# Carrying the second layernorm's mean and scale in the token rows, early slot-table load, and a reordered expert-phase prologue

A Trainium2 kernel in raw Bass, reviewed for correctness before it was run.

## The reference

~~~python
import numpy as np
import jax
import jax.numpy as jnp
def _softmax(x, axis=-1):
    return jax.nn.softmax(x, axis=axis)
def _gelu(x):
    return jax.nn.gelu(x, approximate=True)
def _silu(x):
    return jax.nn.silu(x)
def _sigmoid(x):
    return jax.nn.sigmoid(x)
def _layernorm(x, axis=-1, eps=1e-05):
    m = jnp.mean(x, axis=axis, keepdims=True)
    v = jnp.var(x, axis=axis, keepdims=True)
    return (x - m) / jnp.sqrt(v + eps)
def _scatter_add(tgt, idx, src, axis=0):
    return tgt.at[idx].add(src)
def _segment_sum(src, seg, n):
    return jax.ops.segment_sum(src, seg, n)
kernel_name = 'mk_lm_tower_d1_tok_ids1024_r4_47531c'
def setup_inputs(seed: int=0):
    np.random.seed(seed)
    _w = jnp.asarray
    def _rec_inputs():
        import jax
        import jax.numpy as jnp
        _rk = jax.random.key(seed)
        x = jax.random.randint(jax.random.fold_in(_rk, 1), (32, 128), 0, 12564, jnp.int32)
        return x
    x = _rec_inputs()
    def _L0_tok_setup():
        import jax, jax.numpy as jnp
        import numpy as np
        VOCAB = 50257
        DIM = 256
        PADDING_IDX = 0
        key = jax.random.key(seed)
        k_w, k_ids = jax.random.split(key)
        weight = jax.random.normal(k_w, (VOCAB, DIM), dtype=jnp.float32)
        weight = weight.at[PADDING_IDX].set(0.0)
        input_ids = jax.random.randint(k_ids, (16, 512), 0, VOCAB, dtype=jnp.int64)
        return {'weight': weight, 'input_ids': input_ids}
    _L0_tok_all = _L0_tok_setup()
    _L0_tok_in = {k: v for k, v in _L0_tok_all.items() if k in ('weight',)}
    del _L0_tok_all
    def _L0_attn_setup():
        import jax, jax.numpy as jnp
        import numpy as np
        D_MODEL = 256
        NUM_HEADS = 16
        BATCH = 2
        SEQ = 512
        def _trunc_normal(key, shape, std):
            return jax.random.truncated_normal(key, -3.0, 3.0, shape, dtype=jnp.float32) * std
        key = jax.random.key(seed)
        kx, kq, kk, kv, ko = jax.random.split(key, 5)
        std = (2.0 / (D_MODEL + D_MODEL)) ** 0.5
        return {'X': jax.random.normal(kx, (BATCH, SEQ, D_MODEL), dtype=jnp.float32), 'q_proj': _trunc_normal(kq, (D_MODEL, D_MODEL), std), 'k_proj': _trunc_normal(kk, (D_MODEL, D_MODEL), std), 'v_proj': _trunc_normal(kv, (D_MODEL, D_MODEL), std), 'o_proj': _trunc_normal(ko, (D_MODEL, D_MODEL), std)}
    _L0_attn_all = _L0_attn_setup()
    _L0_attn_in = {k: v for k, v in _L0_attn_all.items() if k in ('q_proj', 'k_proj', 'v_proj', 'o_proj')}
    del _L0_attn_all
    def _L0_ffn_setup():
        import jax, jax.numpy as jnp
        import numpy as np
        CAPACITY_FACTOR = 1.25
        key = jax.random.key(seed)
        k1, k2, k3, k4 = jax.random.split(key, 4)
        B, T, D, F, E = (4, 1024, 256, 1024, 8)
        s = 0.02
        return {'x': jax.random.normal(k1, (B, T, D), dtype=jnp.float32), 'wg': jax.random.normal(k2, (D, E), dtype=jnp.float32) * s, 'W1': jax.random.normal(k3, (E, D, F), dtype=jnp.float32) * s, 'b1': jnp.zeros((E, F), dtype=jnp.float32), 'W2': jax.random.normal(k4, (E, F, D), dtype=jnp.float32) * s, 'b2': jnp.zeros((E, D), dtype=jnp.float32)}
    _L0_ffn_all = _L0_ffn_setup()
    _L0_ffn_in = {k: v for k, v in _L0_ffn_all.items() if k in ('wg', 'W1', 'b1', 'W2', 'b2')}
    del _L0_ffn_all
    return {'x': x, 'L0_tok_weight': _L0_tok_in['weight'], 'L0_attn_q_proj': _L0_attn_in['q_proj'], 'L0_attn_k_proj': _L0_attn_in['k_proj'], 'L0_attn_v_proj': _L0_attn_in['v_proj'], 'L0_attn_o_proj': _L0_attn_in['o_proj'], 'L0_ffn_wg': _L0_ffn_in['wg'], 'L0_ffn_W1': _L0_ffn_in['W1'], 'L0_ffn_b1': _L0_ffn_in['b1'], 'L0_ffn_W2': _L0_ffn_in['W2'], 'L0_ffn_b2': _L0_ffn_in['b2']}
def reference(x, L0_tok_weight, L0_attn_q_proj, L0_attn_k_proj, L0_attn_v_proj, L0_attn_o_proj, L0_ffn_wg, L0_ffn_W1, L0_ffn_b1, L0_ffn_W2, L0_ffn_b2):
    import jax
    import jax.numpy as jnp
    def _L0_tok_ref(weight, input_ids):
        import jax, jax.numpy as jnp
        import numpy as np
        VOCAB = 50257
        DIM = 256
        PADDING_IDX = 0
        return jnp.take(weight, input_ids, axis=0)
    def _L0_attn_ref(X, q_proj, k_proj, v_proj, o_proj):
        import jax, jax.numpy as jnp
        import numpy as np
        D_MODEL = 256
        NUM_HEADS = 16
        BATCH = 2
        SEQ = 512
        def _trunc_normal(key, shape, std):
            return jax.random.truncated_normal(key, -3.0, 3.0, shape, dtype=jnp.float32) * std
        B, S, D = X.shape
        H = NUM_HEADS
        d_k = D // H
        q_w = q_proj.reshape(H, d_k, D)
        k_w = k_proj.reshape(H, d_k, D)
        v_w = v_proj.reshape(H, d_k, D)
        o_w = o_proj.reshape(D, H, d_k).transpose(1, 0, 2)
        q = jnp.einsum('hkd,bsd->bhsk', q_w, X)
        k = jnp.einsum('hkd,bsd->bhsk', k_w, X)
        v = jnp.einsum('hkd,bsd->bhsk', v_w, X)
        scale = 1.0 / jnp.sqrt(jnp.asarray(d_k, dtype=X.dtype))
        scores = jnp.einsum('bhqk,bhsk->bhqs', q, k) * scale
        causal = jnp.tril(jnp.ones((S, S), dtype=bool))
        scores = jnp.where(causal, scores, jnp.asarray(-jnp.inf, dtype=scores.dtype))
        attn = jax.nn.softmax(scores, axis=-1)
        attn_out = jnp.einsum('bhqs,bhsk->bhqk', attn, v)
        return jnp.einsum('hdv,bhsv->bsd', o_w, attn_out)
    def _L0_ffn_ref(x, wg, W1, b1, W2, b2):
        import jax, jax.numpy as jnp
        import numpy as np
        CAPACITY_FACTOR = 1.25
        B, T, D = x.shape
        E = wg.shape[1]
        N = B * T
        capacity = int(N / E * CAPACITY_FACTOR) + 1
        xf = x.reshape(N, D)
        logits = xf @ wg
        scores = jax.nn.softmax(logits, axis=-1)
        top1 = jnp.argmax(scores, axis=-1)
        combine_w = jnp.take_along_axis(scores, top1[:, None], axis=1)[:, 0]
        oh = jax.nn.one_hot(top1, E, dtype=jnp.int32)
        rank = jnp.take_along_axis(jnp.cumsum(oh, axis=0), top1[:, None], axis=1)[:, 0] - 1
        valid = rank < capacity
        trash = E * capacity
        slot = jnp.where(valid, top1 * capacity + rank, trash)
        buf = jnp.zeros((E * capacity + 1, D), dtype=x.dtype).at[slot].set(xf)
        eb = buf[:E * capacity].reshape(E, capacity, D)
        h = jax.nn.gelu(jnp.einsum('ecd,edf->ecf', eb, W1) + b1[:, None, :], approximate=False)
        y = jnp.einsum('ecf,efd->ecd', h, W2) + b2[:, None, :]
        yf = y.reshape(E * capacity, D)
        gathered = yf[jnp.minimum(slot, E * capacity - 1)]
        out_flat = jnp.where(valid[:, None], gathered, 0.0) * combine_w[:, None]
        return out_flat.reshape(B, T, D)
    h = _L0_tok_ref(L0_tok_weight, x)
    h = h + _L0_attn_ref(_layernorm(h, axis=-1), L0_attn_q_proj, L0_attn_k_proj, L0_attn_v_proj, L0_attn_o_proj)
    h = h + _L0_ffn_ref(_layernorm(h, axis=-1), L0_ffn_wg, L0_ffn_W1, L0_ffn_b1, L0_ffn_W2, L0_ffn_b2)
    return h
_drawn_inputs = setup_inputs
def setup_inputs(seed=0):
    import zlib
    import numpy as np
    out = dict(_drawn_inputs(seed))
    spreads = {'L0_ffn_b1': (0.0, 0.8), 'L0_ffn_b2': (0.0, 0.423)}
    factors = {'L0_ffn_W1': 2.767}
    for name, (base, spread) in spreads.items():
        noise = np.random.default_rng([zlib.crc32(name.encode()), seed]).standard_normal(out[name].shape)
        drawn = base * np.exp(spread * noise) if base else spread * noise
        out[name] = jnp.asarray(drawn.astype(out[name].dtype))
    for name, factor in factors.items():
        out[name] = (out[name] * factor).astype(out[name].dtype)
    return out
~~~

## The kernel before

This version passed the check below.

Parts that the change does not touch are left out, as marked.

~~~python
from contextlib import ExitStack
import concourse.bass as bass
from concourse import mybir
P = 128
F32 = mybir.dt.float32
F32R = mybir.dt.float32r
BF16 = mybir.dt.bfloat16
U32 = mybir.dt.uint32
I32 = mybir.dt.int32
ALU = mybir.AluOpType
ACT = mybir.ActivationFunctionType
AX_X = mybir.AxisListType.X
EPS = 1e-5
MASKED = -1e30
RING = 4
UNITS = 8
AHEAD = 6
ROW = 260
class Turn:
    def __init__(self, n, off, period):
        self.n, self.off, self.period = n, off, period
        self.slot = off % period
    def times(self, per, more=0):
        base = per * self.off + more
        return base if isinstance(self.n, int) else self.n * (per * self.period) + base
    def round(self, per, more=0):
        base = per * (self.off // self.period) + more
        return base if isinstance(self.n, int) else self.n * per + base
    def back(self, k):
        return Turn(self.n, self.off - k, self.period)
def wait(engine, semaphore, value):
    if isinstance(value, int) and value <= 0:
        return
    engine.wait_ge(semaphore, value)
def hold(engine, semaphore, value):
    wait(engine, semaphore, value)
    if not isinstance(value, int):
        engine.nop(nofuse=True)
def lm_block(nc, x, table, wq, wk, wv, wo, wg, W1, b1, W2, b2, out):
    NB, S = x.shape
    D = table.shape[1]
    E, _, F = W1.shape
    H, DK = 16, D // 16
    N = NB * S
    CAP = int(N / E * 1.25) + 1
    KC = D // P
    GB = 2
    NG = NB // GB
    GT = GB * S
    QUADS = H // 4
    PARTS = 3
    KS_ROWS = 6 * DK
    SCALE = float(DK) ** -0.5
    NT = 6
    TS = -(-CAP // NT)
    TS += TS % 2
    SL = NT * TS
    NH = SL // 2
    FC = F // P
    NOWHERE = 1 << 20
    assert S == P and TS <= P and NH <= 512
    tab = nc.dram_tensor("token_of_slot", [E * SL, 1], U32)
    rows = nc.dram_tensor("h_rows", [N, ROW], F32)
    qparts = [nc.dram_tensor(f"q_parts{i}", [PARTS, D, GT], BF16) for i in range(RING)]
    kparts = [nc.dram_tensor(f"k_parts{i}", [PARTS, D, GT], BF16) for i in range(RING)]
    outf = out.rearrange("b s d -> (b s) d")
    with ExitStack() as whole:
        def sb_in(scope):
            return lambda name, shape, dt: scope.enter_context(nc.sbuf_tensor(name, shape, dt))
        sb = sb_in(whole)
        def sem(name):
            return whole.enter_context(nc.semaphore(name))
        bank = {n: whole.enter_context(nc.psum_tensor(n, [P, 512], F32))
                for n in ("S0", "S1", "C0", "C1", "PV", "M0", "M1", "M2")}
        bS = [bank["S0"], bank["S1"]]
        bC = [bank["C0"], bank["C1"]]
        bPV, bM0, bM1, bM2 = bank["PV"], bank["M0"], bank["M1"], bank["M2"]
        identf = sb("identf", [P, P], F32)
        raw = [sb(f"w_raw{q}", [P, 2 * KC * F], F32) for q in range(2)]
        b1t = sb("b1t", [P, E * FC], F32)
        halfneg = sb("halfneg", [P, 8], F32)
        d_raw = [sem(f"d_raw{q}") for q in range(2)]
        def load_experts(eng, e, q):
            eng.dma_start(raw[q][:, 0:KC * F].rearrange("p (k f) -> p k f", k=KC),
                          W1[bass.ds(e, 1)].rearrange("a (k p) f -> p (a k) f", p=P)).then_inc(d_raw[q], 16)
            eng.dma_start(raw[q][:, KC * F:].rearrange("p (c d) -> p c d", c=FC),
                          W2[bass.ds(e, 1)].rearrange("a (c p) d -> p (a c) d", p=P)).then_inc(d_raw[q], 16)
        attention_phase(nc, sb_in, sem, locals())
        expert_phase(nc, sb_in, sem, locals())
def attention_phase(nc, sb_in, sem, v):
    x, table, wq, wk, wv, wo, wg, b1 = (v[n] for n in ("x", "table", "wq", "wk", "wv", "wo", "wg", "b1"))
    NB, S, D, E, H, DK, CAP, KC, GB, NG, GT, QUADS = (
        v[n] for n in ("NB", "S", "D", "E", "H", "DK", "CAP", "KC", "GB", "NG", "GT", "QUADS"))
    PARTS, KS_ROWS, SCALE, SL, FC, NOWHERE, N = (
        v[n] for n in ("PARTS", "KS_ROWS", "SCALE", "SL", "FC", "NOWHERE", "N"))
    tab, rows, qparts, kparts, outf = (v[n] for n in ("tab", "rows", "qparts", "kparts", "outf"))
    bS, bC, bPV, bM0, bM1, bM2 = (v[n] for n in ("bS", "bC", "bPV", "bM0", "bM1", "bM2"))
    identf, b1t, halfneg, raw, load_experts = (v[n] for n in ("identf", "b1t", "halfneg", "raw", "load_experts"))
    BIG = float(NOWHERE)
    with ExitStack() as scope:
        sb = sb_in(scope)
        identb = sb("identb", [P, P], BF16)
# ... lines 103 to 139 left out
        on = sb("on", [P, GB, D], F32)
        oth = sb("oth", [P, KC, GT], F32R)
        otl = sb("otl", [P, KC, GT], F32R)
        st2 = sb("st2", [P, GB, 6], F32)
        mv2 = sb("mv2", [P, GB, 2], F32)
        ve2 = sb("ve2", [P, GB], F32)
        rs2 = sb("rs2", [P, GB], F32)
        xn2 = sb("xn2", [P, GB, D], F32)
        x2t = sb("x2t", [P, KC, GT], F32)
        lmax = sb("lmax", [P, GB], F32)
        leq = sb("leq", [P, GB, E], F32)
        first = sb("first", [P, GB], F32)
        oh = sb("oh", [P, GB, E], BF16)
# ... lines 153 to 186 left out
        FIRST = AHEAD + 1
        ROUNDS = (NG - 1 - FIRST) // RING
        AFTER = FIRST + RING * ROUNDS
        LAST = NG + AHEAD
# ... lines 191 to 201 left out
        S_LAG, C_LAG, PV_LAG = UNITS + 4, 2 * UNITS + 7, 3 * UNITS + 1
# ... lines 203 to 211 left out
        def _(sp):
# ... lines 213 to 217 left out
            sp.wait_ge(g_set, 1)
            sp.dma_start(tab[:, :].rearrange("(p n) o -> p (n o)", p=96), nowhere[:, :]).then_inc(d_init, 16)
            sp.wait_ge(v_ones, 1)
            for i in range(RING):
# ... lines 222 to 238 left out
            def step(n, i):
# ... lines 240 to 260 left out
                if g:
                    hold(sp, v_w, g.times(1, 1))
                    hg = h[:, bass.ds(g.times(GB), GB), :]
                    sp.dma_start(rows[bass.ds(g.times(GT), GT), :].rearrange("(b p) c -> p b c", p=P),
                                 hg).then_inc(d_rows, 16)
                    sp.dma_start(outf[bass.ds(g.times(GT), GT), :].rearrange("(b p) c -> p b c", p=P),
                                 hg[:, :, 0:D]).then_inc(d_rows, 16)
            steps(sp, step)
            sp.wait_ge(d_rows, 32 * NG)
            sp.wait_ge(d_tab, 32 * NG)
        @block.gpsimd
        def _(pool):
            pool.memset(identf[:, :], 0.0).then_inc(g_cst, 1)
            pool.memset(nowhere[:, :], NOWHERE).then_inc(g_set, 1)
            pool.memset(maskb[:, :, :], 0.0).then_inc(g_cst, 1)
            pool.memset(trib[:, :], 1.0).then_inc(g_cst, 1)
# ... lines 277 to 285 left out
            def store_slots(g, b):
                hold(pool, v_tid, g.times(1, 1))
                hold(pool, v_pos, g.times(1, 1))
                pool.indirect_dma_start(out=tab[:, :],
                                        out_offset=bass.IndirectOffsetOnAxis(ap=pos[:, b:b + 1], axis=0),
                                        in_=tid[:, b:b + 1], in_offset=None,
                                        bounds_check=E * SL - 1, oob_is_err=False).then_inc(d_tab, 16)
            def gather(g):
                wait(pool, d_g[g % RING], 16 * GB * (g // RING))
# ... lines 295 to 304 left out
            pool.wait_ge(v_ve1, 1)
            pool.tensor_tensor(rs1[:, :], ve1[:, :], halfneg[:, 0:GB], ALU.pow).then_inc(p_rs1, 1)
            for g in gathers[:1]:
                gather(g)
            del gathers[:1]
            pool.wait_ge(d_init, 16)
            def step(n, i):
                for s in range(UNITS):
# ... lines 313 to 320 left out
                    if g and s == 2:
                        wait(pool, a_q2, g.times(1, 1))
                        pool.tensor_tensor(qp[:, 2], qr[:, :, :], qp[:, 1], ALU.subtract).then_inc(p_q3, 1)
                    if g and s == 3:
                        wait(pool, a_k2, g.times(1, 1))
                        pool.tensor_tensor(kp[:, 2], kr[:, :, :], kp[:, 1], ALU.subtract).then_inc(p_k3, 1)
                    g = group(n, i + 1)
                    if g and s == 5:
                        wait(pool, v_ve1, g.times(1, 1))
                        pool.tensor_tensor(rs1[:, :], ve1[:, :], halfneg[:, 0:GB], ALU.pow).then_inc(p_rs1, 1)
                    g = group(n, i - 4)
                    if g and s == 7:
                        wait(pool, v_ve2, g.times(1, 1))
                        pool.tensor_tensor(rs2[:, :], ve2[:, :], halfneg[:, 0:GB], ALU.pow).then_inc(p_rs2, 1)
                    g = group(n, i - 6)
                    if g and s in (4, 6):
                        store_slots(g, s // 5)
                    if isinstance(n, int) and gathers and s in (1, 4, 6):
                        gather(gathers.pop(0))
            steps(pool, step)
# ... lines 341 to 410 left out
        def _(pe):
# ... lines 412 to 431 left out
            pe.wait_ge(g_set, 6)
            def passes(dst, lhs, rhs, last_of=None):
                pairs = [(a, b) for k in range(KC) for a, b in ((0, 0), (0, 1), (1, 0))]
                for m, (a, b) in enumerate(pairs):
# ... lines 436 to 450 left out
            def turn_values(dst, g, b):
# ... lines 452 to 454 left out
                last.then_inc(pe_OT, 1)
            pe.wait_ge(v_xn, 1)
            turn4(bM0, xn).then_inc(pe_T, 1)
            def step(n, i):
                for s in range(UNITS):
                    g, u = shift_unit(n, i, s, S_LAG)
                    if g:
                        if u == 0:
                            wait(pe, d_q[g.slot], g.round(48, 48))
                            wait(pe, d_k[g.slot], g.round(48, 48))
                        dst, b = bS[u % 2], u // QUADS
                        wait(pe, v_mx, g.times(UNITS, u - 1))
# ... lines 467 to 475 left out
                    if g:
                        if u == 0:
                            wait(pe, d_sh[g.slot], g.round(16, 16))
                        b = u // QUADS
                        wait(pe, a_exp, g.times(UNITS, u - 1))
# ... lines 481 to 487 left out
                    if g and s == 2:
                        wait(pe, v_h1, g.times(1))
                        wait(pe, a_V, g.times(1, 4) if group(n, i - 1) else NG)
                        turn_values(bM1, g, 1)
                    if g and s == 3:
# ... lines 493 to 508 left out
                    if g and s == 7:
                        wait(pe, v_xn, g.times(1, 1))
                        wait(pe, v_qr, g.times(1))
                        wait(pe, v_on, g.back(4).times(GB, 1))
                        turn4(bM0, xn).then_inc(pe_T, 1)
                    g = group(n, i - 2)
                    if g and s == 4:
                        wait(pe, v_mx, g.times(UNITS, UNITS))
                        wait(pe, a_k1, g.times(1, 3) if group(n, i) else NG)
                        wait(pe, v_kr, g.times(1, 3) if group(n, i) else NG)
                        wait(pe, v_base, g.back(4).times(1, 2))
                        pe.transpose(bM2[0:GB * H, 0:S], mx[g.slot][:, :, :].rearrange("p h b -> p (h b)"), identf[:, :]).then_inc(pe_mT, 1)
# ... lines 521 to 530 left out
                    if g and s == 5:
                        wait(pe, v_xn2, g.times(1, 1))
                        wait(pe, v_base, g.times(1, 1))
                        wait(pe, a_nm, g.times(1, 4) if group(n, i - 2) else NG)
                        turn4(bM2, xn2).then_inc(pe_x2T, 1)
                    if g and s == 6:
                        wait(pe, a_x2t, g.times(1, 1))
                        for b in range(GB):
                            for k in range(KC):
                                last = pe.matmul(bM2[:, b * E:(b + 1) * E], x2t[:, k, b * S:(b + 1) * S],
                                                 wgs[:, k, :], start=(k == 0), stop=(k == KC - 1))
                        last.then_inc(pe_lg, 1)
                    g = group(n, i - 6)
                    if g and s == 0:
                        wait(pe, v_oh, g.times(1, 1))
                        wait(pe, v_dl, g.times(1, 1))
                        pe.matmul(bM2[:, 0:E], trib[:, :], oh[:, 0, :], start=True, stop=True)
                        pe.matmul(bM2[:, E:2 * E], trib[:, :], oh[:, 1, :], start=True, stop=False)
                        pe.matmul(bM2[:, E:2 * E], onesb[:, :], oh[:, 0, :], start=False, stop=True)
                        pe.matmul(bM2[:, 2 * E:3 * E], onesb[:, :], oh[:, 0, :], start=True, stop=False)
                        pe.matmul(bM2[:, 2 * E:3 * E], onesb[:, :], oh[:, 1, :], start=False, stop=True
# ... lines 552 to 558 left out
                    if g and s == 6:
                        wait(pe, a_q1, g.times(1, 4) if group(n, i) else NG)
                        wait(pe, v_qr, g.times(1, 4) if group(n, i) else NG)
                        wait(pe, v_on, g.times(GB, -1))
                        turn_values(bM0, g, 0)
# ... lines 564 to 578 left out
        def _(dve):
            dve.wait_ge(d_x, 16)
            dve.tensor_copy(xf[:, :], xi[:, :]).then_inc(v_xf, 1)
            dve.memset(halfneg[:, :], -0.5).then_inc(v_cst, 1)
            dve.memset(onesb[:, :], 1.0).then_inc(v_ones, 1)
            dve.memset(h[:, :, D:ROW], 0.0).then_inc(v_cst, 1)
# ... lines 585 to 592 left out
            dve.tensor_scalar(iota8[:, :, :], eps_of[:, :].rearrange("p (b e) -> p b e", b=GB), -float(E), None,
                              ALU.add).then_inc(v_cst, 1)
            dve.tensor_scalar(base[:, :], eps_of[:, 0:E], float(SL), -1.0, ALU.mult, ALU.add).then_inc(v_base, 1)
            dve.tensor_scalar(limit[:, :], eps_of[:, 0:E], float(SL), float(CAP - 1), ALU.mult, ALU.add
                              ).then_inc(v_cst, 1)
# ... lines 598 to 604 left out
            dve.wait_ge(v_cst, 6)
            def stats(g, st, mv, ve, s_st, s_mv, s_ve):
                for b in range(GB):
                    last = dve.bn_stats(st[:, b, :], h[:, bass.ds(g.times(GB, b), 1), 0:D].rearrange("p a d -> p (a d)"))
# ... lines 609 to 613 left out
                wait(dve, s_mv, g.times(1, 1))
                dve.tensor_scalar(ve[:, :], mv[:, :, 1], EPS, None, ALU.add).then_inc(s_ve, 1)
            def normalise(g, dst, mv, rs, done):
                for b in range(GB):
                    last = dve.tensor_scalar(dst[:, b, :],
                                             h[:, bass.ds(g.times(GB, b), 1), 0:D].rearrange("p a d -> p (a d)"),
                                             mv[:, b, 0:1], rs[:, b:b + 1], ALU.subtract, ALU.mult)
                last.then_inc(done, 1)
            def stats1(g):
                wait(dve, d_g[g.slot], g.round(16 * GB, 16 * GB))
                hold(dve, v_xn, g.times(1))
                stats(g, st1, mv1, ve1, v_st1, v_mv1, v_ve1)
            def norm1(g):
                wait(dve, p_rs1, g.times(1, 1))
                normalise(g, xn, mv1, rs1, v_xn)
            g0 = group(0, 0)
            stats1(g0)
            norm1(g0)
            def step(n, i):
                def maxima(s):
                    g, u = shift_unit(n, i, s, S_LAG)
# ... lines 635 to 639 left out
                def low_part(g, dst, src, high, high_done, signal):
                    wait(dve, high_done, g.times(1, 1))
                    dve.tensor_tensor(dst[:, :, :], src[:, :].rearrange("p (k t) -> p k t", k=KC),
                                      high[:, :, :].bitcast(F32), ALU.subtract).then_inc(signal, 1)
                def rest_of(g, src, parts, rest, first_done, third_done, rest_done):
                    wait(dve, first_done, g.times(1, 1))
                    wait(dve, third_done, g.times(1))
                    dve.tensor_tensor(rest[:, :, :], src[:, :].rearrange("p (k t) -> p k t", k=KC), parts[:, 0],
                                      ALU.subtract).then_inc(rest_done, 1)
                def divide(g, b, bank):
                    src = bank[:, :].rearrange("p (h c) -> p h c", h=H)
# ... lines 651 to 671 left out
                    rest_of(g0, bM2, kp, kr, a_k1, p_k3, v_kr)
                maxima(3)
                if g4:
                    low_part(g4, otl, bM1, oth, a_oth, v_otl)
                if g5:
                    wait(dve, p_rs2, g5.times(1, 1))
                    normalise(g5, xn2, mv2, rs2, v_xn2)
                maxima(4)
                if nxt:
                    stats1(nxt)
                maxima(5)
                if g4:
                    wait(dve, pe_O, g4.times(1, 1))
# ... lines 685 to 701 left out
            def route(g):
# ... lines 703 to 706 left out
                dve.tensor_tensor(leq[:, :, :], lg, spread(lmax), ALU.is_equal).then_inc(v_leq, 1)
                dve.tensor_tensor(dl[:, :, :], lg, spread(lmax), ALU.subtract).then_inc(v_dl, 1)
                wait(dve, v_leq, g.times(2, 1))
                dve.tensor_tensor(leq[:, :, :], leq[:, :, :], iota8[:, :, :], ALU.mult).then_inc(v_leq, 1)
                wait(dve, v_leq, g.times(2, 2))
                dve.tensor_reduce(first[:, :], leq[:, :, :], AX_X, ALU.min).then_inc(v_first, 1)
                wait(dve, v_first, g.times(1, 1))
                dve.tensor_tensor(oh[:, :, :], iota8[:, :, :], spread(first), ALU.is_equal).then_inc(v_oh, 1)
            def weigh(g):
                wait(dve, a_ex, g.times(1, 1))
                dve.tensor_reduce(se[:, :], ex[:, :, :], AX_X, ALU.add).then_inc(v_se, 1)
                wait(dve, v_se, g.times(1, 1))
                dve.reciprocal(h[:, bass.ds(g.times(GB), GB), D], se[:, :]).then_inc(v_w, 1)
            def place(g):
                wait(dve, pe_rk, g.times(1, 1))
# ... lines 722 to 725 left out
                wait(dve, v_cn, g.times(1, 1))
                dve.tensor_tensor(base[:, :], bM2[:, GB * E:(GB + 1) * E], base[:, :], ALU.add).then_inc(v_base, 1)
                dve.tensor_tensor(over[:, :, :], cn[:, :, :], limit[:, :].unsqueeze(1).to_broadcast([P, GB, E]),
                                  ALU.is_gt).then_inc(v_over, 1)
                wait(dve, v_over, g.times(1, 1))
                dve.scalar_tensor_tensor(out=pl[:, :, :], in0=over[:, :, :], scalar=BIG, in1=cn[:, :, :],
                                         op0=ALU.mult, op1=ALU.add).then_inc(v_pl, 1)
                wait(dve, v_pl, g.times(1, 1))
                dve.tensor_tensor(pm[:, :, :], pl[:, :, :], oh[:, :, :], ALU.mult).then_inc(v_pm, 1)
                wait(dve, v_pm, g.times(1, 1))
                wait(dve, d_tab, g.times(16 * GB))
                dve.tensor_copy(tid[:, :], tid_all[:, bass.ds(g.times(GB), GB)]).then_inc(v_tid, 1)
                with nc.allow_low_precision(reason="slot numbers are whole and far below 2**24"):
                    dve.tensor_reduce(pos[:, :], pm[:, :, :], AX_X, ALU.add).then_inc(v_pos, 1)
            steps(dve, step)
def expert_phase(nc, sb_in, sem, v):
    b2 = v["b2"]
    D, E, KC, F, FC, SL, NT, TS, NH, N = (v[n] for n in ("D", "E", "KC", "F", "FC", "SL", "NT", "TS", "NH", "N"))
    tab, rows, outf = v["tab"], v["rows"], v["outf"]
    bS, bC, bPV, bM0, bM1, bM2 = (v[n] for n in ("bS", "bC", "bPV", "bM0", "bM1", "bM2"))
    identf, b1t, halfneg, raw, d_raw, load_experts = (
        v[n] for n in ("identf", "b1t", "halfneg", "raw", "d_raw", "load_experts"))
    up_bank = [bS[0], bS[1], bC[0], bC[1]]
    down_bank = [bPV, bM2]
    turn_bank = [bM0, bM1]
    NU = 2 * FC
    TURNS = NT // 2
    PIECES = 8
    PC = 2 * KC * F // PIECES
    STATS_AT = 4
    assert KC * F == FC * D and TURNS % 2 == 1
    with ExitStack() as scope:
        sb = sb_in(scope)
        b2s = sb("b2s", [TS, E, D], F32)
        idx = sb("idx", [TS, E, NT], U32)
        idx_in = sb("idx_in", [TS, NT], U32)
        idx_out = sb("idx_out", [TS, NT], U32)
        xs = [sb(f"xs{q}", [TS, NT, ROW], F32) for q in range(2)]
        st = sb("st", [TS, NT, 6], F32)
        mv = sb("mv", [TS, NT, 2], F32)
        ve = sb("ve", [TS, NT], F32)
        rs = sb("rs", [TS, NT], F32)
        xn = sb("xne", [TS, NT, D], F32)
        xh = [sb(f"xh{q}", [P, KC, SL], F32R) for q in range(2)]
        xl = [sb(f"xl{q}", [P, KC, SL], F32R) for q in range(2)]
        wh = [sb(f"weh{q}", [P, 2 * KC * F], F32R) for q in range(2)]
        wl = [sb(f"wel{q}", [P, 2 * KC * F], F32R) for q in range(2)]
        gl = [sb(f"gl{i}", [P, NH], F32) for i in range(4)]
        hh = sb("hh", [P, FC, SL], F32R)
        hl = sb("hl", [P, FC, SL], F32R)
        yb = [sb(f"yb{j}", [TS, D], F32) for j in range(2)]
        ys = [sb(f"ys{j}", [TS, D], F32) for j in range(NT)]
        d_b2, d_idx, v_xs0 = sem("d_b2"), sem("d_idx"), sem("v_xs0")
        d_xs = [sem(f"d_xs{q}") for q in range(2)]
        d_out = [sem(f"d_out{j}") for j in range(NT)]
        e_turn, e_up, e_down = sem("e_turn"), sem("e_up"), sem("e_down")
        a_xh, a_weh, a_gelu, a_hh = sem("a_xh"), sem("a_weh"), sem("a_gelu"), sem("a_hh")
        v_est, v_emv, v_eve, v_exn, v_xl, v_wel, v_hl, v_yb, v_ys = (
            sem("v_" + n) for n in ("est", "emv", "eve", "exn", "xl", "wel", "hl", "yb", "ys"))
        p_ers, p_in, p_out = sem("p_ers"), sem("p_in"), sem("p_out")
        def expert(n, off):
            if isinstance(n, int) and not 0 <= off < E:
                return None
            return Turn(n, off, 2)
        def steps(eng, step):
            step(0, 0)
# ... lines 792 to 794 left out
                    step(n, 2 + c)
            step(0, E - 2)
            step(0, E - 1)
        block = scope.enter_context(nc.Block())
        @block.sync
        def _(sp):
            sp.dma_start(idx[:, :, :], tab[:, :].rearrange("(e p j) o -> p e (j o)", e=E, j=NT)).then_inc(d_idx, 16)
            sp.dma_start(b2s[:, :, :], b2.unsqueeze(0).to_broadcast([TS, E, D])).then_inc(d_b2, 16)
            def step(n, i):
                e = expert(n, i + 2)
                if e:
                    hold(sp, a_weh, e.back(1).times(PIECES))
                    hold(sp, v_wel, e.back(1).times(PIECES))
                    load_experts(sp, e.times(1), e.slot)
            steps(sp, step)
            for j in range(NT):
                sp.wait_ge(d_out[j], 16 * E)
        @block.gpsimd
        def _(pool):
            def tokens_in(e):
                if not (isinstance(e.n, int) and e.off == 0):
                    last = e.back(1)
                    hold(pool, d_xs[last.slot], last.round(16 * NT, 16 * NT))
                pool.tensor_copy(idx_in[:, :], idx[:, bass.ds(e.times(1), 1), :].rearrange("p a j -> p (a j)")
                                 ).then_inc(p_in, 1)
                hold(pool, p_in, e.times(1, 1))
            def tokens_out(e):
                for j in range(NT):
                    hold(pool, d_out[j], e.times(16))
                pool.tensor_copy(idx_out[:, :], idx[:, bass.ds(e.times(1), 1), :].rearrange("p a j -> p (a j)")
                                 ).then_inc(p_out, 1)
                hold(pool, p_out, e.times(1, 1))
            def fetch(e, j):
                pool.indirect_dma_start(out=xs[e.slot][:, j, :], out_offset=None, in_=rows[:, :],
                                        in_offset=bass.IndirectOffsetOnAxis(ap=idx_in[:, j:j + 1], axis=0),
                                        bounds_check=N - 1, oob_is_err=False).then_inc(d_xs[e.slot], 16)
            def scale_of(e):
                wait(pool, v_eve, e.times(1, 1))
                pool.tensor_tensor(rs[:, :], ve[:, :], halfneg[0:TS, 0:NT], ALU.pow).then_inc(p_ers, 1)
            pool.wait_ge(d_idx, 16)
            pool.wait_ge(v_xs0, 1)
            tokens_in(expert(0, 0))
            for j in range(NT):
                fetch(expert(0, 0), j)
            scale_of(expert(0, 0))
            pool.wait_ge(v_xs0, 2)
            tokens_in(expert(0, 1))
            for j in range(NT):
                fetch(expert(0, 1), j)
            def step(n, i):
                e, e1, e2 = expert(n, i), expert(n, i + 1), expert(n, i + 2)
                if e1:
                    scale_of(e1)
                tokens_out(e)
                if e2:
                    tokens_in(e2)
                for j in range(NT):
                    hold(pool, v_ys, e.times(NT, j + 1))
                    pool.indirect_dma_start(out=outf,
                                            out_offset=bass.IndirectOffsetOnAxis(ap=idx_out[:, j:j + 1], axis=0),
                                            in_=ys[j][:, :], in_offset=None,
                                            bounds_check=N - 1, oob_is_err=False).then_inc(d_out[j], 16)
                    if e2:
                        fetch(e2, j)
            steps(pool, step)
        @block.scalar
        def _(act):
            def split(e, c):
                q = e.slot
                wait(act, d_raw[q], e.round(32, 32))
                wait(act, e_down, e.back(1).times(NT))
                act.activation(wh[q][:, c * PC:(c + 1) * PC], raw[q][:, c * PC:(c + 1) * PC], ACT.Copy
                               ).then_inc(a_weh, 1)
            def turned(e, r):
                wait(act, e_turn, e.times(TURNS, r + 1))
                act.activation(xh[e.slot][:, :, 2 * r * TS:2 * (r + 1) * TS],
                               turn_bank[r % 2][:, 0:KC * 2 * TS].rearrange("p (k t) -> p k t", k=KC), ACT.Copy
# ... lines 872 to 877 left out
            def step(n, i):
                e, e1 = expert(n, i), expert(n, i + 1)
                def rounded(u):
                    half, f = divmod(u, FC)
                    cols = slice(half * NH, (half + 1) * NH)
                    wait(act, e_down, e.back(1).times(NT, (half + 1) * NT // 2))
                    wait(act, a_gelu, e.times(NU, u + 1))
                    act.activation(hh[:, f, cols], gl[u % 4][:, :], ACT.Copy).then_inc(a_hh, 1)
                for u in range(NU):
                    wait(act, e_up, e.times(NU, u + 1))
                    hold(act, v_hl, e.times(NU, u - 3))
                    act.activation(gl[u % 4][:, :], up_bank[u % 4][:, 0:NH], ACT.Gelu,
                                   bias=b1t[:, bass.ds(e.times(FC, u % FC), 1)]).then_inc(a_gelu, 1)
                    if u:
                        rounded(u - 1)
# ... lines 893 to 902 left out
        def _(pe):
            def turn(e, r):
                wait(pe, v_exn, e.times(NT, 2 * r + 2))
                wait(pe, v_xl, e.times(TURNS, r - 1 if r == 2 else r))
                for k in range(KC):
                    for j in range(2):
# ... lines 909 to 914 left out
            def step(n, i):
# ... lines 916 to 918 left out
                w2 = [w[q][:, KC * F:].rearrange("p (c d) -> p c d", c=FC) for w in (wh, wl)]
                xt = [xh[q], xl[q]]
                ht = [hh, hl]
                three = ((0, 0), (0, 1), (1, 0))
                for u in range(NU):
                    half, f = divmod(u, FC)
                    wait(pe, v_xl, e.times(TURNS, TURNS))
                    wait(pe, v_wel, e.times(PIECES, PIECES // 2))
                    wait(pe, a_gelu, e.times(NU, u - 3))
                    terms = [(k, a, b) for k in range(KC) for a, b in three]
                    for m, (k, a, b) in enumerate(terms):
                        last = pe.matmul(up_bank[u % 4][:, 0:NH], w1[a][:, k, f * P:(f + 1) * P],
                                         xt[b][:, k, half * NH:(half + 1) * NH],
                                         start=(m == 0), stop=(m == len(terms) - 1))
                    last.then_inc(e_up, 1)
                for j in range(NT):
                    wait(pe, v_hl, e.times(NU, FC * (1 + j // (NT // 2))))
                    wait(pe, v_wel, e.times(PIECES, PIECES))
                    wait(pe, v_yb, e.times(NT, j - 1))
                    terms = [(c, a, b) for c in range(FC) for a, b in three]
                    for m, (c, a, b) in enumerate(terms):
                        last = pe.matmul(down_bank[j % 2][0:TS, 0:D], ht[a][:, c, j * TS:(j + 1) * TS],
                                         w2[b][:, c, :], start=(m == 0), stop=(m == len(terms) - 1))
                    last.then_inc(e_down, 1)
                    if e1 and j < TURNS:
                        turn(e1, j)
            steps(pe, step)
        @block.vector
        def _(dve):
            for q in range(2):
                dve.memset(xs[q][:, :, :], 0.0).then_inc(v_xs0, 1)
            def split(e, c):
                q = e.slot
                wait(dve, a_weh, e.times(PIECES, c + 1))
                dve.tensor_tensor(wl[q][:, c * PC:(c + 1) * PC], raw[q][:, c * PC:(c + 1) * PC],
                                  wh[q][:, c * PC:(c + 1) * PC].bitcast(F32), ALU.subtract).then_inc(v_wel, 1)
            def stats(e, j):
                if j == 0:
                    wait(dve, d_xs[e.slot], e.round(16 * NT, 16 * NT))
                    hold(dve, v_exn, e.times(NT))
                dve.bn_stats(st[:, j, :], xs[e.slot][:, j, 0:D]).then_inc(v_est, 1)
            def aggregate(e):
                hold(dve, v_est, e.times(NT, NT))
                for j in range(NT):
                    last = dve.bn_aggr(mv[:, j, :], st[:, j, :])
                last.then_inc(v_emv, 1)
                wait(dve, v_emv, e.times(1, 1))
                dve.tensor_scalar(ve[:, :], mv[:, :, 1], EPS, None, ALU.add).then_inc(v_eve, 1)
            def normalise(e, j):
                wait(dve, p_ers, e.times(1, 1))
                wait(dve, e_turn, e.times(TURNS))
                dve.tensor_scalar(xn[:, j, :], xs[e.slot][:, j, 0:D], mv[:, j, 0:1], rs[:, j:j + 1],
                                  ALU.subtract, ALU.mult).then_inc(v_exn, 1)
            def turned(e, r):
                wait(dve, a_xh, e.times(TURNS, r + 1))
                at = slice(2 * r * TS, 2 * (r + 1) * TS)
                dve.tensor_tensor(xl[e.slot][:, :, at],
                                  turn_bank[r % 2][:, 0:KC * 2 * TS].rearrange("p (k t) -> p k t", k=KC),
                                  xh[e.slot][:, :, at].bitcast(F32), ALU.subtract).then_inc(v_xl, 1)
            e0 = expert(0, 0)
            for c in range(PIECES):
                split(e0, c)
            for j in range(NT):
                stats(e0, j)
            aggregate(e0)
            for j in range(NT):
                normalise(e0, j)
            for r in range(TURNS):
                turned(e0, r)
            dve.wait_ge(d_b2, 16)
            def step(n, i):
                e, e1 = expert(n, i), expert(n, i + 1)
                for u in range(NU):
                    half, f = divmod(u, FC)
                    cols = slice(half * NH, (half + 1) * NH)
                    wait(dve, a_hh, e.times(NU, u + 1))
                    dve.tensor_tensor(hl[:, f, cols], gl[u % 4][:, :], hh[:, f, cols].bitcast(F32), ALU.subtract
                                      ).then_inc(v_hl, 1)
                    if e1 and STATS_AT <= u < STATS_AT + NT:
                        stats(e1, u - STATS_AT)
                    if e1 and u == STATS_AT + NT:
                        aggregate(e1)
                    if e1 and u >= NU - 3:
                        normalise(e1, 2 * (u - NU + 3))
                        normalise(e1, 2 * (u - NU + 3) + 1)
                if e1:
                    split(e1, 0)
                    split(e1, 1)
                for j in range(NT):
                    wait(dve, e_down, e.times(NT, j + 1))
                    wait(dve, v_ys, e.times(NT, j - 1))
                    dve.tensor_tensor(yb[j % 2][:, :], down_bank[j % 2][0:TS, 0:D],
                                      b2s[:, bass.ds(e.times(1), 1), :].rearrange("p a d -> p (a d)"), ALU.add
                                      ).then_inc(v_yb, 1)
                    wait(dve, v_yb, e.times(NT, j + 1))
                    wait(dve, d_out[j], e.times(16))
                    dve.scalar_tensor_tensor(out=ys[j][:, :], in0=yb[j % 2][:, :],
                                             scalar=xs[e.slot][:, j, D:D + 1], in1=xs[e.slot][:, j, 0:D],
                                             op0=ALU.mult, op1=ALU.add).then_inc(v_ys, 1)
                    if e1 and j < TURNS:
                        turned(e1, j)
# ... lines 1020 to 1023 left out
_INS = ["x", "L0_tok_weight", "L0_attn_q_proj", "L0_attn_k_proj", "L0_attn_v_proj", "L0_attn_o_proj",
        "L0_ffn_wg", "L0_ffn_W1", "L0_ffn_b1", "L0_ffn_W2", "L0_ffn_b2"]
def kernel(**inputs):
# ... lines 1027 to 1032 left out
    for name in _INS:
        a = _np.ascontiguousarray(inputs[name])
        arrays[f"in_{name}_dram"] = a
        args.append(nc.dram_tensor(f"in_{name}_dram", a.shape, _mybir.dt.from_np(a.dtype), kind="ExternalInput").ap())
    nb, s = inputs["x"].shape
    d = inputs["L0_tok_weight"].shape[1]
    args.append(nc.dram_tensor("out_0_dram", (nb, s, d), _mybir.dt.float32, kind="ExternalOutput").ap())
# ... lines 1040 to 1043 left out
~~~

## The change

The expert phase stops recomputing layernorm statistics for the rows it gathers. The attention phase already has the mean and reciprocal deviation, so it writes them into two spare columns of each 260-wide row, and the expert phase uses them as per-partition scalars. The slot table is loaded into SBUF at the end of the attention phase, and each gathered tile gets its own semaphore so that normalising can start tile by tile. The first expert's splits, normalisations and turns are interleaved, its first up-projections start after two of the three turns, and the routing-rank matmuls move one unit later.

~~~diff
--- before.py
+++ after.py
@@ -78,8 +78,10 @@
         identf = sb("identf", [P, P], F32)
         raw = [sb(f"w_raw{q}", [P, 2 * KC * F], F32) for q in range(2)]
         b1t = sb("b1t", [P, E * FC], F32)
         halfneg = sb("halfneg", [P, 8], F32)
+        idx = sb("idx", [TS, E, NT], U32)
+        d_idx = sem("d_idx")
         d_raw = [sem(f"d_raw{q}") for q in range(2)]
         def load_experts(eng, e, q):
             eng.dma_start(raw[q][:, 0:KC * F].rearrange("p (k f) -> p k f", k=KC),
                           W1[bass.ds(e, 1)].rearrange("a (k p) f -> p (a k) f", p=P)).then_inc(d_raw[q], 16)
@@ -92,9 +94,10 @@
     NB, S, D, E, H, DK, CAP, KC, GB, NG, GT, QUADS = (
         v[n] for n in ("NB", "S", "D", "E", "H", "DK", "CAP", "KC", "GB", "NG", "GT", "QUADS"))
     PARTS, KS_ROWS, SCALE, SL, FC, NOWHERE, N = (
         v[n] for n in ("PARTS", "KS_ROWS", "SCALE", "SL", "FC", "NOWHERE", "N"))
-    tab, rows, qparts, kparts, outf = (v[n] for n in ("tab", "rows", "qparts", "kparts", "outf"))
+    tab, rows, qparts, kparts, outf, idx, d_idx, NT = (
+        v[n] for n in ("tab", "rows", "qparts", "kparts", "outf", "idx", "d_idx", "NT"))
     bS, bC, bPV, bM0, bM1, bM2 = (v[n] for n in ("bS", "bC", "bPV", "bM0", "bM1", "bM2"))
     identf, b1t, halfneg, raw, load_experts = (v[n] for n in ("identf", "b1t", "halfneg", "raw", "load_experts"))
     BIG = float(NOWHERE)
     with ExitStack() as scope:
@@ -142,9 +145,8 @@
         otl = sb("otl", [P, KC, GT], F32R)
         st2 = sb("st2", [P, GB, 6], F32)
         mv2 = sb("mv2", [P, GB, 2], F32)
         ve2 = sb("ve2", [P, GB], F32)
-        rs2 = sb("rs2", [P, GB], F32)
         xn2 = sb("xn2", [P, GB, D], F32)
         x2t = sb("x2t", [P, KC, GT], F32)
         lmax = sb("lmax", [P, GB], F32)
         leq = sb("leq", [P, GB, E], F32)
@@ -265,10 +267,11 @@
                                  hg).then_inc(d_rows, 16)
                     sp.dma_start(outf[bass.ds(g.times(GT), GT), :].rearrange("(b p) c -> p b c", p=P),
                                  hg[:, :, 0:D]).then_inc(d_rows, 16)
             steps(sp, step)
+            sp.wait_ge(d_tab, 32 * NG)
+            sp.dma_start(idx[:, :, :], tab[:, :].rearrange("(e p j) o -> p e (j o)", e=E, j=NT)).then_inc(d_idx, 16)
             sp.wait_ge(d_rows, 32 * NG)
-            sp.wait_ge(d_tab, 32 * NG)
         @block.gpsimd
         def _(pool):
             pool.memset(identf[:, :], 0.0).then_inc(g_cst, 1)
             pool.memset(nowhere[:, :], NOWHERE).then_inc(g_set, 1)
@@ -330,9 +333,9 @@
                         pool.tensor_tensor(rs1[:, :], ve1[:, :], halfneg[:, 0:GB], ALU.pow).then_inc(p_rs1, 1)
                     g = group(n, i - 4)
                     if g and s == 7:
                         wait(pool, v_ve2, g.times(1, 1))
-                        pool.tensor_tensor(rs2[:, :], ve2[:, :], halfneg[:, 0:GB], ALU.pow).then_inc(p_rs2, 1)
+                        pool.tensor_tensor(mv2[:, :, 1], ve2[:, :], halfneg[:, 0:GB], ALU.pow).then_inc(p_rs2, 1)
                     g = group(n, i - 6)
                     if g and s in (4, 6):
                         store_slots(g, s // 5)
                     if isinstance(n, int) and gathers and s in (1, 4, 6):
@@ -540,9 +543,9 @@
                                 last = pe.matmul(bM2[:, b * E:(b + 1) * E], x2t[:, k, b * S:(b + 1) * S],
                                                  wgs[:, k, :], start=(k == 0), stop=(k == KC - 1))
                         last.then_inc(pe_lg, 1)
                     g = group(n, i - 6)
-                    if g and s == 0:
+                    if g and s == 1:
                         wait(pe, v_oh, g.times(1, 1))
                         wait(pe, v_dl, g.times(1, 1))
                         pe.matmul(bM2[:, 0:E], trib[:, :], oh[:, 0, :], start=True, stop=True)
                         pe.matmul(bM2[:, E:2 * E], trib[:, :], oh[:, 1, :], start=True, stop=False)
@@ -616,17 +619,17 @@
             def normalise(g, dst, mv, rs, done):
                 for b in range(GB):
                     last = dve.tensor_scalar(dst[:, b, :],
                                              h[:, bass.ds(g.times(GB, b), 1), 0:D].rearrange("p a d -> p (a d)"),
-                                             mv[:, b, 0:1], rs[:, b:b + 1], ALU.subtract, ALU.mult)
+                                             mv[:, b, 0:1], rs(b), ALU.subtract, ALU.mult)
                 last.then_inc(done, 1)
             def stats1(g):
                 wait(dve, d_g[g.slot], g.round(16 * GB, 16 * GB))
                 hold(dve, v_xn, g.times(1))
                 stats(g, st1, mv1, ve1, v_st1, v_mv1, v_ve1)
             def norm1(g):
                 wait(dve, p_rs1, g.times(1, 1))
-                normalise(g, xn, mv1, rs1, v_xn)
+                normalise(g, xn, mv1, lambda b: rs1[:, b:b + 1], v_xn)
             g0 = group(0, 0)
             stats1(g0)
             norm1(g0)
             def step(n, i):
@@ -674,9 +677,10 @@
                 if g4:
                     low_part(g4, otl, bM1, oth, a_oth, v_otl)
                 if g5:
                     wait(dve, p_rs2, g5.times(1, 1))
-                    normalise(g5, xn2, mv2, rs2, v_xn2)
+                    dve.tensor_copy(h[:, bass.ds(g5.times(GB), GB), D + 1:D + 3], mv2[:, :, :])
+                    normalise(g5, xn2, mv2, lambda b: mv2[:, b, 1:2], v_xn2)
                 maxima(4)
                 if nxt:
                     stats1(nxt)
                 maxima(5)
@@ -740,9 +744,9 @@
             steps(dve, step)
 def expert_phase(nc, sb_in, sem, v):
     b2 = v["b2"]
     D, E, KC, F, FC, SL, NT, TS, NH, N = (v[n] for n in ("D", "E", "KC", "F", "FC", "SL", "NT", "TS", "NH", "N"))
-    tab, rows, outf = v["tab"], v["rows"], v["outf"]
+    rows, outf, idx, d_idx = v["rows"], v["outf"], v["idx"], v["d_idx"]
     bS, bC, bPV, bM0, bM1, bM2 = (v[n] for n in ("bS", "bC", "bPV", "bM0", "bM1", "bM2"))
     identf, b1t, halfneg, raw, d_raw, load_experts = (
         v[n] for n in ("identf", "b1t", "halfneg", "raw", "d_raw", "load_experts"))
     up_bank = [bS[0], bS[1], bC[0], bC[1]]
@@ -751,21 +755,15 @@
     NU = 2 * FC
     TURNS = NT // 2
     PIECES = 8
     PC = 2 * KC * F // PIECES
-    STATS_AT = 4
     assert KC * F == FC * D and TURNS % 2 == 1
     with ExitStack() as scope:
         sb = sb_in(scope)
         b2s = sb("b2s", [TS, E, D], F32)
-        idx = sb("idx", [TS, E, NT], U32)
         idx_in = sb("idx_in", [TS, NT], U32)
         idx_out = sb("idx_out", [TS, NT], U32)
         xs = [sb(f"xs{q}", [TS, NT, ROW], F32) for q in range(2)]
-        st = sb("st", [TS, NT, 6], F32)
-        mv = sb("mv", [TS, NT, 2], F32)
-        ve = sb("ve", [TS, NT], F32)
-        rs = sb("rs", [TS, NT], F32)
         xn = sb("xne", [TS, NT, D], F32)
         xh = [sb(f"xh{q}", [P, KC, SL], F32R) for q in range(2)]
         xl = [sb(f"xl{q}", [P, KC, SL], F32R) for q in range(2)]
         wh = [sb(f"weh{q}", [P, 2 * KC * F], F32R) for q in range(2)]
@@ -774,16 +772,15 @@
         hh = sb("hh", [P, FC, SL], F32R)
         hl = sb("hl", [P, FC, SL], F32R)
         yb = [sb(f"yb{j}", [TS, D], F32) for j in range(2)]
         ys = [sb(f"ys{j}", [TS, D], F32) for j in range(NT)]
-        d_b2, d_idx, v_xs0 = sem("d_b2"), sem("d_idx"), sem("v_xs0")
-        d_xs = [sem(f"d_xs{q}") for q in range(2)]
+        d_b2, v_xs0 = sem("d_b2"), sem("v_xs0")
+        d_xs = [[sem(f"d_xs{q}_{j}") for j in range(NT)] for q in range(2)]
         d_out = [sem(f"d_out{j}") for j in range(NT)]
         e_turn, e_up, e_down = sem("e_turn"), sem("e_up"), sem("e_down")
         a_xh, a_weh, a_gelu, a_hh = sem("a_xh"), sem("a_weh"), sem("a_gelu"), sem("a_hh")
-        v_est, v_emv, v_eve, v_exn, v_xl, v_wel, v_hl, v_yb, v_ys = (
-            sem("v_" + n) for n in ("est", "emv", "eve", "exn", "xl", "wel", "hl", "yb", "ys"))
-        p_ers, p_in, p_out = sem("p_ers"), sem("p_in"), sem("p_out")
+        v_exn, v_xl, v_wel, v_hl, v_yb, v_ys = (sem("v_" + n) for n in ("exn", "xl", "wel", "hl", "yb", "ys"))
+        p_in, p_out = sem("p_in"), sem("p_out")
         def expert(n, off):
             if isinstance(n, int) and not 0 <= off < E:
                 return None
             return Turn(n, off, 2)
@@ -797,9 +794,10 @@
             step(0, E - 1)
         block = scope.enter_context(nc.Block())
         @block.sync
         def _(sp):
-            sp.dma_start(idx[:, :, :], tab[:, :].rearrange("(e p j) o -> p e (j o)", e=E, j=NT)).then_inc(d_idx, 16)
+            for j in range(NT):
+                sp.wait_ge(d_xs[0][j], 16)
             sp.dma_start(b2s[:, :, :], b2.unsqueeze(0).to_broadcast([TS, E, D])).then_inc(d_b2, 16)
             def step(n, i):
                 e = expert(n, i + 2)
                 if e:
@@ -813,9 +811,10 @@
         def _(pool):
             def tokens_in(e):
                 if not (isinstance(e.n, int) and e.off == 0):
                     last = e.back(1)
-                    hold(pool, d_xs[last.slot], last.round(16 * NT, 16 * NT))
+                    for j in range(NT):
+                        hold(pool, d_xs[last.slot][j], last.round(16, 16))
                 pool.tensor_copy(idx_in[:, :], idx[:, bass.ds(e.times(1), 1), :].rearrange("p a j -> p (a j)")
                                  ).then_inc(p_in, 1)
                 hold(pool, p_in, e.times(1, 1))
             def tokens_out(e):
@@ -826,26 +825,20 @@
                 hold(pool, p_out, e.times(1, 1))
             def fetch(e, j):
                 pool.indirect_dma_start(out=xs[e.slot][:, j, :], out_offset=None, in_=rows[:, :],
                                         in_offset=bass.IndirectOffsetOnAxis(ap=idx_in[:, j:j + 1], axis=0),
-                                        bounds_check=N - 1, oob_is_err=False).then_inc(d_xs[e.slot], 16)
-            def scale_of(e):
-                wait(pool, v_eve, e.times(1, 1))
-                pool.tensor_tensor(rs[:, :], ve[:, :], halfneg[0:TS, 0:NT], ALU.pow).then_inc(p_ers, 1)
+                                        bounds_check=N - 1, oob_is_err=False).then_inc(d_xs[e.slot][j], 16)
             pool.wait_ge(d_idx, 16)
             pool.wait_ge(v_xs0, 1)
             tokens_in(expert(0, 0))
             for j in range(NT):
                 fetch(expert(0, 0), j)
-            scale_of(expert(0, 0))
             pool.wait_ge(v_xs0, 2)
             tokens_in(expert(0, 1))
             for j in range(NT):
                 fetch(expert(0, 1), j)
             def step(n, i):
-                e, e1, e2 = expert(n, i), expert(n, i + 1), expert(n, i + 2)
-                if e1:
-                    scale_of(e1)
+                e, e2 = expert(n, i), expert(n, i + 2)
                 tokens_out(e)
                 if e2:
                     tokens_in(e2)
                 for j in range(NT):
@@ -921,9 +914,9 @@
                 ht = [hh, hl]
                 three = ((0, 0), (0, 1), (1, 0))
                 for u in range(NU):
                     half, f = divmod(u, FC)
-                    wait(pe, v_xl, e.times(TURNS, TURNS))
+                    wait(pe, v_xl, e.times(TURNS, TURNS - 1 + half))
                     wait(pe, v_wel, e.times(PIECES, PIECES // 2))
                     wait(pe, a_gelu, e.times(NU, u - 3))
                     terms = [(k, a, b) for k in range(KC) for a, b in three]
                     for m, (k, a, b) in enumerate(terms):
@@ -944,48 +937,43 @@
                         turn(e1, j)
             steps(pe, step)
         @block.vector
         def _(dve):
-            for q in range(2):
-                dve.memset(xs[q][:, :, :], 0.0).then_inc(v_xs0, 1)
+            dve.memset(xs[0][:, :, :], 0.0).then_inc(v_xs0, 1)
             def split(e, c):
                 q = e.slot
                 wait(dve, a_weh, e.times(PIECES, c + 1))
                 dve.tensor_tensor(wl[q][:, c * PC:(c + 1) * PC], raw[q][:, c * PC:(c + 1) * PC],
                                   wh[q][:, c * PC:(c + 1) * PC].bitcast(F32), ALU.subtract).then_inc(v_wel, 1)
-            def stats(e, j):
-                if j == 0:
-                    wait(dve, d_xs[e.slot], e.round(16 * NT, 16 * NT))
-                    hold(dve, v_exn, e.times(NT))
-                dve.bn_stats(st[:, j, :], xs[e.slot][:, j, 0:D]).then_inc(v_est, 1)
-            def aggregate(e):
-                hold(dve, v_est, e.times(NT, NT))
-                for j in range(NT):
-                    last = dve.bn_aggr(mv[:, j, :], st[:, j, :])
-                last.then_inc(v_emv, 1)
-                wait(dve, v_emv, e.times(1, 1))
-                dve.tensor_scalar(ve[:, :], mv[:, :, 1], EPS, None, ALU.add).then_inc(v_eve, 1)
             def normalise(e, j):
-                wait(dve, p_ers, e.times(1, 1))
+                rows_of = xs[e.slot]
+                wait(dve, d_xs[e.slot][j], e.round(16, 16))
                 wait(dve, e_turn, e.times(TURNS))
-                dve.tensor_scalar(xn[:, j, :], xs[e.slot][:, j, 0:D], mv[:, j, 0:1], rs[:, j:j + 1],
-                                  ALU.subtract, ALU.mult).then_inc(v_exn, 1)
+                dve.tensor_scalar(xn[:, j, :], rows_of[:, j, 0:D], rows_of[:, j, D + 1:D + 2],
+                                  rows_of[:, j, D + 2:D + 3], ALU.subtract, ALU.mult).then_inc(v_exn, 1)
             def turned(e, r):
                 wait(dve, a_xh, e.times(TURNS, r + 1))
                 at = slice(2 * r * TS, 2 * (r + 1) * TS)
                 dve.tensor_tensor(xl[e.slot][:, :, at],
                                   turn_bank[r % 2][:, 0:KC * 2 * TS].rearrange("p (k t) -> p k t", k=KC),
                                   xh[e.slot][:, :, at].bitcast(F32), ALU.subtract).then_inc(v_xl, 1)
             e0 = expert(0, 0)
-            for c in range(PIECES):
+            for c in range(PIECES // 2):
                 split(e0, c)
-            for j in range(NT):
-                stats(e0, j)
-            aggregate(e0)
-            for j in range(NT):
-                normalise(e0, j)
-            for r in range(TURNS):
-                turned(e0, r)
+            normalise(e0, 0)
+            normalise(e0, 1)
+            split(e0, 4)
+            normalise(e0, 2)
+            normalise(e0, 3)
+            turned(e0, 0)
+            split(e0, 5)
+            normalise(e0, 4)
+            normalise(e0, 5)
+            turned(e0, 1)
+            split(e0, 6)
+            turned(e0, 2)
+            split(e0, 7)
+            dve.memset(xs[1][:, :, :], 0.0).then_inc(v_xs0, 1)
             dve.wait_ge(d_b2, 16)
             def step(n, i):
                 e, e1 = expert(n, i), expert(n, i + 1)
                 for u in range(NU):
@@ -993,15 +981,10 @@
                     cols = slice(half * NH, (half + 1) * NH)
                     wait(dve, a_hh, e.times(NU, u + 1))
                     dve.tensor_tensor(hl[:, f, cols], gl[u % 4][:, :], hh[:, f, cols].bitcast(F32), ALU.subtract
                                       ).then_inc(v_hl, 1)
-                    if e1 and STATS_AT <= u < STATS_AT + NT:
-                        stats(e1, u - STATS_AT)
-                    if e1 and u == STATS_AT + NT:
-                        aggregate(e1)
-                    if e1 and u >= NU - 3:
-                        normalise(e1, 2 * (u - NU + 3))
-                        normalise(e1, 2 * (u - NU + 3) + 1)
+                    if e1 and u >= NU - NT:
+                        normalise(e1, u - NU + NT)
                 if e1:
                     split(e1, 0)
                     split(e1, 1)
                 for j in range(NT):
~~~

## The check

The check is the build for the chip, then a run in the instruction-level simulator with its race detector on. The run must end, and the outputs must be finite and agree with the reference within bounds. The ways it can end:

A. it passes
B. a data race: two accesses to the same memory (SBUF, PSUM or DRAM) that nothing orders, a PSUM bank conflict among them
C. a semaphore race: a wait that different increments can meet, or an increment or clear that is not ordered with a wait and can change what the wait sees
D. deadlock or hang: instructions wait on each other for ever, whether the build finds the cycle, the simulator stops, or the run times out
E. NaN or inf turns up in an output or on the way
F. wrong values: finite, but they differ from the reference by more than the check allows
G. a read of memory that was never written or still holds another tile's data, or an access out of bounds
H. the build refuses the kernel: no space, an operand or instruction that the hardware rules do not allow, or a check of the builder such as low-precision accumulation
I. the chip stops the program with an error

## The review, before the run

**mv2 as the scale buffer.** `bn_aggr` writes mv2 and the `tensor_scalar` that increments `v_ve2` reads its variance. Pool waits on `v_ve2` before overwriting `mv2[:, :, 1]`, so that write-after-read is ordered. DVE waits on `p_rs2` before the new copy and `normalise`. The next group's statistics come later in DVE order than `normalise(g5, ...)`, and wait for its `v_xn2` in lines left out. No overlap found.

**New columns of h.** `D + 1:D + 3` receive mean and reciprocal deviation. The start-up memset covers `D:ROW`, and `dve.wait_ge(v_cst, 6)` follows it. The copy has no increment. SP reads the row only after `v_w`, which a later DVE instruction raises through xn2, logits, exp and `weigh`. The old `normalise` already relied on one increment for its last instruction.

**idx.** Its DMA follows `sp.wait_ge(d_tab, 32 * NG)`. That is 512, exactly 16 groups × 2 scatters × 16. The initial fill precedes the scatters through `d_init`. Pool still waits on `d_idx`. idx is in the outer scope, so expert tensors cannot reuse its bytes while the load is in flight. It costs 192 bytes per partition in the attention phase. `d_rows` is still awaited before the block ends.

**d_xs[q][j].** Each semaphore gets 16 per fetch, and `round(16, 16)` gives 16·(e//2)+16. The next fetch on the same semaphore follows `v_ys` for that tile. DVE raises that only after its own wait on the previous fetch. SP's wait for 16 on `d_xs[0][j]` is safe: expert 2's fetch needs `v_ys`, hence `d_b2`, hence the DMA that SP issues after that wait. Splitting the semaphores is what makes a wait per tile sound.

**Prologue.** The old DVE order needed all eight `a_weh` before any normalise, so ACT finishes its splits first.
- Tiles 0 and 1 give `v_exn` 2, enough for turn 0.
- Tiles 2 and 3 give 4; with `v_xl` 1 this allows turn 1.
- Tiles 4 and 5 give 6, and turn 2 needs only `v_xl` 1.

Every DVE `turned` therefore has its PE turn available. The late memset of `xs[1]` delays only expert 1's gather, which is first needed at u = 10 of step 0. No cycle.

**Earlier up-projection.** TS is 108, SL 648, NH 324. Turns cover columns 0–216, 216–432 and 432–648. Half 0 needs two turns and half 1 three, matching `TURNS - 1 + half`. PE's half-0 reads are disjoint from turn 2's writes. Interleaved strided accesses already ran unordered in the passing version: ACT wrote turn 2 of xh while DVE read turn 1. Reuse of bM0 by the next expert is still guarded in `turn`.

**Steady loop.** u = 10..15 covers tiles 0..5. `e_turn` protects xn, and all six are normalised before the down loop's turns. Removed statistics buffers have no visible reader.

**Values.** Column order agrees with `subtract` then `mult`. Slots never filled hold zeros, giving (0−0)·0. Stale slots hold finite rows. No unwritten memory is read. Net semaphore growth is six. Pointer scalars are fp32 `[P, 1]`.

**Least trusted: the rank matmuls at `s == 1`.** They share bM2 with the K projection, whose exact unit is not shown. If K sat at unit 1 earlier in the code and waited on `v_base`, PE would block before its own rank matmuls. The visible schedule points to a later unit. DVE consumes K's bM2 after the earlier maxima and immediately before `maxima(3)`. Some other PE products are consumed just after the maxima of their own unit: bM1's turn at unit 3 is read after `maxima(3)`. That suggests K at unit 2. The transpose at unit 4 still waits for `v_base` and `v_kr`. Scores at unit 1 need only the previous step's last maxima, so DVE waiting for `pe_rk` should not close a loop.

Chances: A 0.82, B 0.04, C 0.02, D 0.06, E 0.01, F 0.02, G 0.01, H 0.02, I 0.00.

Forecast: A.

## The result

The version passed the check.

## Which parts matter

Each of these was run through the same check:

- the change without its part at lines 764 to 801 (from `st = sb("st", [TS, NT, 6], F32)`) of the kernel before: was refused by the build ("AssertionError: semaphore name "d_idx" already allocated /   line 1027, in kernel: lm_block(nc, *args) /   line 91, in lm_block: expert_phase(nc, sb_in, sem, locals())")

## Why

**Gather semaphores.** The wait before normalising went from a full count of 96 per expert to one tile at a time. `d_xs = [[sem(f"d_xs{q}_{j}") for j in range(NT)] for q in range(2)]` makes `wait(dve, d_xs[e.slot][j], e.round(16, 16))` exact, since one gather raises each semaphore by 16 per use. The next gather on the same semaphore follows `hold(pool, v_ys, e.times(NT, j + 1))`, and DVE raises that count only after its own wait on the previous gather. Keeping one semaphore per parity and waiting for 16, 32, … would have been the slip. The Trainium skill's page "DMA: Bandwidth & Descriptors" says that completions of DMAs in flight on one semaphore mix, so such a count does not identify a tile (not run).

**Statistics in the row.** Pool overwrites `mv2[:, :, 1]` only after `v_ve2`, which the DVE instruction that reads the variance raises. DVE waits on `p_rs2` before it copies `mv2` into `D + 1:D + 3`. SP stores the row after `hold(sp, v_w, g.times(1, 1))`, and `v_w` comes from a later DVE instruction. The expert phase reads `D + 1` as mean and `D + 2` as scale, in the order of `ALU.subtract, ALU.mult`. Swapped columns would have given finite wrong values (not run).

**Slot table.** The load now sits behind `sp.wait_ge(d_tab, 32 * NG)`, 512, which is 16 groups × 2 scatters × 16. In front of that wait it could read a table still being scattered into (not run). `idx` belongs to the outer scope, so its bytes outlast the attention phase, and Pool still waits on `d_idx`.

The one run with a part left out concerns this move. Without the edit at lines 764 to 801, `expert_phase` allocates `d_idx` a second time, and the build refuses the kernel because the name is already allocated. That shows the old allocation had to go. It says nothing about the ordering, or about whether the other edits in that part are needed.

**Prologue.** On DVE, tiles 0 and 1 bring `v_exn` to 2, which PE's turn 0 needs. Tiles 2 and 3 bring it to 4, and `turned(e0, 0)` brings `v_xl` to 1; turn 1 needs both. Tiles 4 and 5 bring `v_exn` to 6, and turn 2 needs that with `v_xl` at 1. Each `turned` on DVE therefore stands after everything its PE turn waits for in the printed code. With `turned(e0, 1)` placed before tiles 2 and 3, DVE would wait for turn 1 while PE's turn 1 waited for `v_exn` 4 from further down DVE's list (not run).

**SP's new wait.** SP waits for 16 on each `d_xs[0][j]` before loading `b2s`. The first gathers for expert 0 need `v_xs0` 1, from DVE's first instruction, and nothing from `b2s`. Expert 2's gathers on those semaphores need `v_ys`, which comes after `dve.wait_ge(d_b2, 16)`, so they cannot meet SP's wait early.

**Earlier up-projection.** TS is 108 and NH is 324. Two turns cover columns 0 to 432, enough for half 0; half 1 ends at 648 and needs the third. `TURNS - 1 + half` gives 2 and 3. Waiting for 2 in both halves would drop the direct wait on the third turn, which writes columns 432 to 648; what order remained would come only indirectly, for example through `a_gelu` and `v_hl` (not run).

**Not settled.** The rank matmuls at `s == 1` share bM2 with work in lines left out. The pass shows the order holds as a whole, but the printed code does not prove each link. No run isolates the other edits.

## On a chip

The pass does not show that the rearranged order saves time, and no chip run is shown. The copy into `D + 1:D + 3` has no increment of its own and relies on the later `v_w`; the code puts several semaphore waits between them, while the Trainium skill's page "VectorE: DVE Perf Modes" warns that DVE program order alone does not make a result visible to a following DVE instruction.

## The review in hindsight

The forecast of A was right. The deciding step was counting the prologue engine by engine: `v_exn` 2, 4 and 6 against turns 0, 1 and 2, with turn 2 needing only `v_xl` 1. That rules out one possible deadlock, as far as the printed waits show. The second was tracing what must happen before a `d_xs` semaphore rises again, including the less obvious chain from `v_ys` through `d_b2` back to SP's own wait.

The up-projection was worked with real columns: 216 per turn against a half of 324. The review also used the earlier passing version as evidence, noting that ACT could already write turn 2 of `xh` while DVE read turn 1.

The place given least trust, the rank matmuls at `s == 1`, rested on an inference about lines not printed, and the review said so. The pass agrees with the forecast but does not confirm that the K projection sits at unit 2. The move of `d_idx` was checked for scope and ordering. The duplicate name, the only dependency a run exposed, was not mentioned; since the change removes the old allocation, that is no error.

## What to carry to other kernels

When a wait for a whole batch of DMAs becomes a wait per tile, give each tile its own semaphore, and check that its next DMA is issued only behind a wait for the previous one's completion. When a prologue is interleaved, write down each count as the producing engine reaches it, and compare it with what the other engine needs before it can answer. When a buffer and its semaphore move to an outer scope, remove the old allocation in the same edit: here a semaphore name allocated twice stopped the build.
